# A change to a kernel

A Trainium2 kernel in raw Bass. Each change is traced through the code before it is run; then its result is given, and at the end why.

## The inputs

From the reference program:

~~~python
kernel_name = 'mk_decoder_preln_d1_seqx_r8_4b6805'
~~~

The reference program's inputs, by name, type and shape:

~~~text
x: float32 [4, 512, 128]
ctx_1024: float32 [4, 77, 128]
mask_Bx1x1xS2_bk0: bool [4, 1, 1, 77]
L0_attn_Wq: float32 [128, 128]
L0_attn_bq: float32 [128]
L0_attn_Wk: float32 [128, 128]
L0_attn_bk: float32 [128]
L0_attn_Wv: float32 [128, 128]
L0_attn_bv: float32 [128]
L0_attn_Wp: float32 [128, 128]
L0_attn_bp: float32 [128]
L0_xattn_Wq: float32 [128, 128]
L0_xattn_Wk: float32 [128, 128]
L0_xattn_Wv: float32 [128, 128]
L0_xattn_Wo: float32 [128, 128]
L0_ffn_gate_W: float32 [128, 8]
L0_ffn_gate_b: float32 [8]
L0_ffn_expert_W: float32 [8, 128, 128]
L0_ffn_expert_b: float32 [8, 128]
~~~

## The kernel

This version passes the check below. Parts that the changes do not touch are left out, as marked.

~~~python
from contextlib import ExitStack
import numpy as np
import concourse.bass as bass
from concourse import mybir
F32 = mybir.dt.float32
BF16 = mybir.dt.bfloat16
U8 = mybir.dt.uint8
ALU = mybir.AluOpType
ACT = mybir.ActivationFunctionType
X_AXIS = mybir.AxisListType.X
B, S, D, H, E = 4, 512, 128, 16, 8
DH = D // H
S2 = 77
T = S // 128
PAIRS = H // 2
GROUPS = H // 4
SCALE = float(1.0 / np.sqrt(np.float32(DH)))
MASKED = -(2.0 ** 30)
FUTURE = -3.0e38
FLOOR, LEAST_WEIGHT, TOP_K = 1e-4, 0.1, 2
LN_EPS = 1e-5
VW = DH + 1
STEP, SLOT = 8, 64
MASK_ROW, MAX_ROW, ROWS = 6, 62, 64
Q_PARTS = (0, 0, 0, 1, 1, 2)
K_PARTS = (0, 1, 2, 0, 1, 0)
STACK_DMAS = len(Q_PARTS)
TILE = 32
TILED_PEAKS = ((0, 0),)
PEAKS = [(0, (0, 1, 2, 3))] + [(1, (p, p + 1)) for p in (0, 2)] + [(t, (p,)) for t in (2, 3) for p in range(4)]
TILE_PEAKS = (((0, 0), (1, 128)), ((2, 0),), ((3, 0),))
XPEAKS = [(n, min(n + 6, T * PAIRS)) for n in range(0, T * PAIRS, 6)]
SCORES = ([[(0, j, 0)] for j in range(4)]
          + [[(0, j, 3), (128, j, 1)] for j in range(4)]
          + [[(0, j, 2), (256, j + 2, 2)] for j in (0, 1)])
PROB_PLACE = {(kt, j): (u, col) for u, unit in enumerate(SCORES) for col, j, kt in unit}
VALUES = [((0,), 1), ((1, 3), 3), ((2,), 4)]
SCORE_PAIRS = len(SCORES) // 2
XPROBS = 6
BANKS, CAUSAL_BANKS = 8, (6, 7)
SUMMED_BY_DVE = ((B - 1, 1), (B - 1, 3))
BOTH = "peak", "xpeak", "scores", "xscores"
ACT_COPY, DVE_COPY, POOL_PASS = ("act", 0.48, 0.17), ("dve", 0.61, 0.13), ("pool", 1.15, 0.1)
COSTS = {
# ... lines 45 to 49 left out
    "split_q": (0, (ACT_COPY, POOL_PASS)), "split_k": (0, (ACT_COPY, POOL_PASS)), "split_xq": (0, (ACT_COPY, POOL_PASS)),
    "split_peaks": (0, (("dve", 0.85, 0.1),)), "turn_peaks": (0.22, (("act", 0.5, 0.1), ("act", 1.25, 1.2))),
    "split_xpeaks": (0, (("dve", 0.85, 0.1),)), "turn_xpeaks": (0.22, (("act", 0.5, 0.1), ("act", 1.25, 1.2))),
    "take_mix": (0, (ACT_COPY,)), "mix": (0.43, (("dve", 0.62, 0.1),)),
    "turn_mix": (0.43, (ACT_COPY,)), "add_attention": (0.87, (("dve", 0.75, 0.13),)),
    "xvalues": (0.86, (ACT_COPY,)), "xmix": (0.43, (("dve", 0.62, 0.1),)),
    "gate": (0.25, (("dve", 0.75, 0.1), ("act", 0.25, 0.1))), "choose": (0, (("dve", 4.6, 0.1),)),
    "turn_gate": (0.07, (("act", 0.22, 0.1),)), "expert_bias": (0.25, (DVE_COPY,)), "expert": (0.86, (DVE_COPY,)),
    "sum_experts": (0, (("pool", 2.9, 0.1),)),
# ... lines 59 to 61 left out
LATENCY, HOP, SWITCH, ISSUE, LAND = 0.22, 0.05, 0.0, 0.645, 1.9
WINDOW, BUSY, COLD, FILLER, FILL = 3.413, 1.34, 0.5, 0.216, 0.7
DRAIN, FORCE, CHILL = 0.09, 0, 0
BIAS = ((0.0,) * 4,) * 8
AHEAD = {'peak': 4, 'tile_peak': 3, 'xpeak': 2, 'scores': 2, 'xscores': 5, 'expert': 5}
ORDER = ('scores', 'experts', 'cross', 'scale', 'peaks', 'prepare', 'attend', 'context')
def cost(step):
    kind, b, k = step
    if kind == "peak":
        t, heads = PEAKS[k[1]]
        n = len(heads)
        return n * (t + 3) * 128 / 2400, (("dve", 0.1 + 2 * n * (t + 1) * 128 / 960, 0.1),)
    if kind == "tile_peak":
        return (1.9, 1.3, 1.4)[k[1]], (("dve", (0.56, 0.47, 0.61)[k[1]], 0.1),)
    if kind == "xpeak":
        n = XPEAKS[k][1] - XPEAKS[k][0]
        return 0.036 * n, (("dve", 0.1 + 0.16 * n, 0.1),)
    if kind == "scores":
        return 0.22, (("act", 0.94, 0.13), ("pool", 0.6, 0.05))
    if kind == "xscores":
        return 0.22, (("act", 0.94, 0.13),)
    if kind == "values":
        return (0.86, 0.86, 0.43)[k[1]], ()
    return COSTS[kind]
def tile_of(step):
    kind, _, k = step
    if kind == "tile_peak":
        return 32, (k[2],)
    if kind in BOTH:
        return 64, (0, 1, 2, 3)
    return 16 if kind in ("values", "xvalues") else 128, (0, 1, 2, 3)
def chains():
    def norm(b, n):
        return [("ln_stats", b, n), ("ln_norm", b, n), ("turn_x", b, n)]
    c = {name: [] for name in ORDER}
    for b in range(B):
        c["prepare"] += norm(b, 0)
        if (b, 0) in TILED_PEAKS:
            c["prepare"] += [("project_kt", b, 0), ("project_qt", b, 0)]
        c["prepare"] += [("project_q", b, 0), ("project_k", b, 0), ("split_q", b, 0), ("split_k", b, 0),
                         ("project_v", b, 0)]
        if b == 0:
            c["context"] += [("context_keys", 0, 0), ("split_context", 0, 0)] + [("context_values", n, 0) for n in range(B)]
        for f in range(2):
            if (b, f) in TILED_PEAKS:
                c["peaks"] += [("tile_peak", b, (2 * f + g, i, j)) for g in range(2) for i in range(len(TILE_PEAKS))
                               for j in range(4)]
            else:
                c["peaks"] += [("peak", b, (f, u)) for u in range(len(PEAKS))]
            c["peaks"] += [("split_peaks", b, f), ("turn_peaks", b, f)]
        for g in range(GROUPS):
            c["scores"] += [("scores", b, (g, u)) for u in range(SCORE_PAIRS)]
            c["attend"] += [("values", b, (g, v)) for v in range(len(VALUES))] + [("take_mix", b, g), ("mix", b, g)]
        c["scale"] += [("turn_mix", b, 0), ("add_attention", b, 0)] + norm(b, 1)
        c["scale"] += [("project_xq", b, 0), ("split_xq", b, 0)] + [("xpeak", b, u) for u in range(len(XPEAKS))]
        c["scale"] += [("split_xpeaks", b, 0), ("turn_xpeaks", b, 0)]
        c["cross"] += [("xscores", b, n) for n in range(XPROBS // 2)]
        for g in range(GROUPS):
            c["cross"] += [("xvalues", b, g)] + [("xscores", b, n) for n in (2 * g + 3,) if n < PAIRS]
            c["cross"] += [("xmix", b, g)] + [("xscores", b, n) for n in (2 * g + 4,) if n < PAIRS]
        c["cross"] += [("turn_mix", b, 1), ("add_attention", b, 1)]
        c["experts"] += norm(b, 2) + [("gate", b, 0), ("choose", b, 0)] + [("expert", b, u) for u in range(3)]
        c["experts"] += [("turn_gate", b, 0), ("expert_bias", b, 0), ("sum_experts", b, 0)]
        for u in range(3, 2 * T):
            c["experts"] += [("expert", b, u)] + [("sum_experts", b, u // 2)] * (u % 2)
        c["experts"] += [("store", b, 0)]
    return c
def last_peak(b, f):
    return ("tile_peak", b, (2 * f + 1, len(TILE_PEAKS) - 1, 3)) if (b, f) in TILED_PEAKS else ("peak", b, (f, len(PEAKS) - 1))
def values_of(n, v=2):
    return "values", n // 4, (n % 4, v)
def xvalues_before(b, pair):
    n = H * b + 2 * pair - XPROBS
    return [("xvalues", *divmod(n // 4, 4))] if n >= 0 else []
def needs(step):
    kind, b, k = step
    free = [values_of(4 * (b - 2) + 3)] * (b >= 2)
    n = {"ln_norm": lambda: [("ln_stats", b, k)],
         "turn_x": lambda: [("ln_norm", b, k)],
         "project_kt": lambda: [("turn_x", b, 0)],
         "project_qt": lambda: [("turn_x", b, 0)],
         "project_q": lambda: [("turn_x", b, 0)] + [("stacked", b - 1, "q")] * (b > 0) + free,
         "project_k": lambda: [("turn_x", b, 0)] + [("stacked", b - 1, "k")] * (b > 0) + free,
         "project_v": lambda: [("turn_x", b, 0)] + free,
         "split_q": lambda: [("project_q", b, 0)],
         "split_k": lambda: [("project_k", b, 0)],
         "split_xq": lambda: [("project_xq", b, 0)],
         "tile_peak": lambda: [("project_kt", b, 0), ("queries", b, k[0])],
         "peak": lambda: [("stacked", b, "q"), ("stacked", b, "k")],
         "split_peaks": lambda: [last_peak(b, k)],
         "turn_peaks": lambda: [("split_peaks", b, k)] + [("scores", b - 1, (2 * k, 0))] * (b > 0),
         "scores": lambda: [("turn_peaks", b, k[0] // 2), ("stacked", b, "q"), ("stacked", b, "k")] + (
             [values_of(4 * b + k[0] - 2)] if 4 * b + k[0] >= 2 else []),
         "values": lambda: [("project_v", b, 0), ("scores", b, (k[0], (1, 3, 4)[k[1]]))] + (
             [("take_mix", *divmod(4 * b + k[0] - 1, 4))] if k[1] == 0 and 4 * b + k[0] else []),
         "take_mix": lambda: [("values", b, (k, 2))],
         "mix": lambda: [("take_mix", b, k)] + [("turn_mix", b - 1, 0)] * (k == 0 and b > 0),
         "turn_mix": lambda: [("xmix" if k else "mix", b, 3)],
         "add_attention": lambda: [("turn_mix", b, k)],
         "ln_stats": lambda: [("add_attention", b, k - 1)] * (k > 0),
         "project_xq": lambda: [("turn_x", b, 1)] + ([("stacked", b - 1, "x")] if b else [("stacked", -1, "x")]),
         "xpeak": lambda: [("stacked", b, "x"), ("stacked", -1, "x")],
         "split_xpeaks": lambda: [("xpeak", b, len(XPEAKS) - 1)],
         "turn_xpeaks": lambda: [("split_xpeaks", b, 0)],
         "xscores": lambda: [("turn_xpeaks", b, 0)] + xvalues_before(b, k),
         "xvalues": lambda: [("xscores", b, 2 * k + 1), ("context_values", b, 0)],
         "xmix": lambda: [("xvalues", b, k)] + [("turn_mix", b - 1, 1)] * (k == 0 and b > 0),
         "gate": lambda: [("turn_x", b, 2)],
         "choose": lambda: [("gate", b, 0)],
         "expert": lambda: [("turn_x", b, 2), ("choose", b, 0)],
         "turn_gate": lambda: [("choose", b, 0)],
         "expert_bias": lambda: [("turn_gate", b, 0)],
         "sum_experts": lambda: [("expert", b, 2 * k + 1), ("expert_bias", b, 0)],
         "split_context": lambda: [("context_keys", 0, 0), ("split_k", 0, 0)],
         "context_keys": lambda: [("split_k", 0, 0)],
         "store": lambda: [("sum_experts", b, 3)]}
    return n.get(kind, lambda: [])()
STACKS = {"split_q": ("q", 3, 2, 1), "split_k": ("k", 3, 2, 1), "split_xq": ("x", 3, 2, 1), "split_context": ("x", 3, 2, 1)}
def plan():
    left = {name: list(steps) for name, steps in chains().items()}
    free = dict.fromkeys(("act", "dve", "pool", "dma"), 0.0)
    tiles, issue, mode = [0.0] * 4, 3.0, None
    bank_free, bank_uses, fulls = [0.0] * BANKS, [(i, 0) for i in range(BANKS)], [0] * BANKS
    takes = [0] * BANKS
    for i in CAUSAL_BANKS:
        bank_free[i] = 8.0
    done, begun, place, steps, norms, turned = {}, {}, {}, [], [], set()
    before, full, taken = {}, {}, {}
# ... lines 190 to 193 left out
    def clock(t):
        n = int(t / WINDOW)
        for m in range(len(clocks), n + 1):
            clocks[m] = 1.0 if m and activity.get(m - 1, 0.0) >= 1.28 else COLD
        return clocks[n]
    def run(start, full, share):
        t, todo = start, full
        while todo > 1e-9:
            rate, n = clock(t), int(t / WINDOW)
            edge = (n + 1) * WINDOW + 1e-6
            part = min(todo, (edge - t) * rate)
            activity[n] = activity.get(n, 0.0) + part * share
            t, todo = t + part / rate, todo - part
        recent.append((start, t, full * share))
        return t
    def lately(t):
        total = 0.0
        for a, b, w in recent[-60:]:
            if b > t - WINDOW and a < t:
                total += w * (min(b, t) - max(a, t - WINDOW)) / max(b - a, 1e-6)
        return total
    def has_bank(step):
        return cost(step)[0] and not (step[0] == "values" and step[2][1])
    def free_at(step):
        if step[0] in BOTH:
            return [max(bank_free[i:i + 2]) for i in range(BANKS - 1)]
        return bank_free
    while any(left.values()):
        best = None
        for rank, name in enumerate(ORDER):
            if not left[name]:
                continue
            step = left[name][0]
            kind, b = step[0:2]
            if any(x not in done for x in needs(step)):
                continue
            if kind == "ln_norm" and len(norms) > 1 and norms[-2] not in turned:
                continue
            pe = cost(step)[0]
            start = max([loaded.get(step, 0.0)] + [done[x] for x in needs(step)])
            switch = False
            if pe:
# ... lines 236 to 239 left out
                    start = max(start, min(free_at(step)))
                if kind in AHEAD and len(ahead[kind]) >= AHEAD[kind]:
                    start = max(start, ahead[kind][-AHEAD[kind]])
            key = (start + SWITCH * switch + BIAS[rank][b], rank)
            if best is None or key < best[0]:
                best = (key, start, name, step, switch)
        _, start, name, step, switch = best
        kind, b, k = step
        pe, work = cost(step)
        left[name].pop(0)
# ... lines 250 to 274 left out
        for engine, busy, lag in work:
# ... lines 276 to 285 left out
        if kind in STACKS:
# ... lines 287 to 293 left out
        if pe:
            if has_bank(step):
                frees, both = free_at(step), kind in BOTH
                fit = [i for i in range(len(frees)) if frees[i] <= start]
                def crowd(i):
                    return sum(0 <= n < BANKS and bank_free[n] <= start for n in ((i - 1, i + 2) if both else (i - 1, i + 1)))
                i = min(fit, key=lambda i: (crowd(i), -frees[i])) if fit else min(range(len(frees)), key=lambda i: frees[i])
                held = range(i, i + 2) if both else (i,)
                place[step], before[step] = i, tuple(sorted({bank_uses[n] for n in held}))
                fulls[i] += 2 if both else 1
                takes[i] += 1
                full[step], taken[step] = fulls[i], takes[i]
                for n in held:
                    bank_uses[n] = i, takes[i]
                    bank_free[n] = t + HOP if kind != "values" else 1e9
                    if kind in ("project_q", "project_k", "project_xq"):
                        bank_free[n] = made[1] + 2 * HOP
                    elif kind in ("turn_peaks", "turn_xpeaks"):
                        bank_free[n] = made[0] + 2 * HOP
                    elif kind == "scores":
                        bank_free[n] = made[0] + 2 * HOP
            elif kind == "values":
                first = ("values", b, (k[0], 0))
                place[step], full[step], taken[step] = place[first], full[first], taken[first]
        if kind == "take_mix":
            bank_free[place[("values", b, (k, 0))]] = t
        if kind in AHEAD:
            ahead[kind].append(t)
        if kind == "ln_norm":
# ... lines 323 to 326 left out
SCHEDULE, PLACE, BEFORE, FULL, TAKEN = plan()
def uses(*kinds):
    return {x: n + 1 for n, x in enumerate(x for x in SCHEDULE if x[0] in kinds)}
STATS = uses("ln_stats")
NORM = uses("ln_norm")
NORMS = list(NORM)
def decoder_layer(nc, x, ctx_t, mask, wq, bq, wk, bk, wq_t, bq_t, wk_t, bk_t, wv, bv, wp, bp, xwq, xwk,
                  xwv, xwo,
                  gate_w, gate_b, expert_w, expert_b, out):
    with ExitStack() as stack:
        def sb(name, shape, dt=F32):
            return stack.enter_context(nc.sbuf_tensor(name, shape, dt))
        def sem(name):
            return stack.enter_context(nc.semaphore(name))
        banks = stack.enter_context(nc.psum_tensor("banks", [128, BANKS, 512], F32))
# ... lines 342 to 356 left out
        rank = sb("rank", [128, T, E])
# ... lines 358 to 375 left out
        full = {n: sb(f"full_{n}", [D, S]) for n in kinds}
        parts = {n: sb(f"parts_{n}", [D, 3, S], BF16) for n in kinds}
        q_stack = sb("q_stack", [128, 2, PAIRS, S], BF16)
        k_stack = sb("k_stack", [128, 2, PAIRS, S], BF16)
        xq_stack = sb("xq_stack", [128, PAIRS, S], BF16)
        xk_stack = sb("xk_stack", [128, PAIRS, B * S2], BF16)
        v_s = sb("v_s", [128, 2, T, H, VW])
        xv_s = sb("xv_s", [128, B, H, VW])
        peaks = sb("peaks", [128, 2, T, 4, 2])
        peak_rest = sb("peak_rest", [128, 2, T, 4, 2])
        peak_parts = sb("peak_parts", [128, 2, T, 2, 2, 4], BF16)
# ... lines 387 to 391 left out
        probs = sb("probs", [128, 2, 10, 512])
        xprobs = sb("xprobs", [128, XPROBS, 512])
        mix_t = sb("mix_t", [128, 2, 512])
        share = sb("share", [128, 2, 2, T, 4])
        mixed = sb("mixed", [128, 2, T, D])
        mixed_t = sb("mixed_t", [D, 2, S])
        g = {n: sb(f"g_{n}", [128, T, E]) for n in
# ... lines 399 to 414 left out
        cleared, cleared_by_dve, cleared_by_act = sem("cleared"), sem("cleared_by_dve"), sem("cleared_by_act")
# ... lines 416 to 427 left out
        stacked = {n: [sem(f"stacked_{n}{i}") for i in range(2)] for n in kinds}
# ... lines 429 to 436 left out
        dve_chain, pool_chain = sem("dve_chain"), sem("pool_chain")
        block = stack.enter_context(nc.Block())
        FIRST = [(wk_ts[:], wk_t), (wq_ts[:], wq_t), (bk_ts[:], bk_t), (bq_ts[:], bq_t)]
        SECOND = [(wq_s[:], wq), (bq_s[:], bq), (wk_s[:], wk), (bk_s[:], bk)]
        FOR_V = [(wv_s[:], wv), (bv_s[:], bv.partition_broadcast(128))]
        REST = [(xwk_s[:], xwk), (ctx_s[:], ctx_t), (mask_s[:], mask.partition_broadcast(128)), (xwv_s[:], xwv),
# ... lines 443 to 445 left out
        CLEARED = ["zeros", "ones_b", "minus_half", "ident", "spread_slot", "ident_b", "causal", "v_s", "xk_stack", "xv_s",
                   "expert_b_s", "rank"]
        N_XK = STACK_DMAS + 1 + 1 + 2
        PROJECTED = {"project_q": "q", "project_k": "k", "project_xq": "x"}
        SPLIT = {"split_q": "q", "split_k": "k", "split_xq": "x"}
        def wait_cleared(eng, name):
            eng.wait_ge(cleared, CLEARED.index(name) + 1)
        def wide(a):
            return a[:].unsqueeze(2).broadcast_to([128, T, E])
        def bank_of(step, s=0):
            return banks[:, PLACE[step] + s]
        def both_banks(step):
            return banks[:, PLACE[step]:PLACE[step] + 2]
        def full_of(step):
            return bank_full[PLACE[step]]
        def taken_of(step):
            return bank_taken[PLACE[step]]
        def wait_full(eng, step):
            eng.wait_ge(full_of(step), FULL[step])
        def wait_taken(eng, step):
            eng.wait_ge(taken_of(step), TAKEN[step])
        def summed_by_pool(n):
            return sum(divmod(m, T) not in SUMMED_BY_DVE for m in range(n))
        def lane(a, j):
            return a[TILE * j:TILE * j + TILE]
        def in_slot(a, s, rows=ROWS):
            return a[SLOT * s:SLOT * s + rows]
# ... lines 473 to 485 left out
            def stack_free(b):
                if b >= 2:
                    wait_full(sp, values_of(4 * (b - 2) + 3))
            def copy_rows(n, nth, of, stack, cols, done):
                for part, ready in enumerate((high_ready[n], middle_ready[n], low_ready[n])):
                    sp.wait_ge(ready, nth)
                    for i in range(len(of)):
                        if of[i] == part:
                            sp.dma_start(stack[i:128:STEP], parts[n][:, part, 0:cols]).then_inc(done, 16)
# ... lines 495 to 536 left out
        def _(pool):
            gp = nc.gpsimd
            chain = [0]
            def link(ins):
                chain[0] += 1
                ins.then_inc(pool_chain, 1)
                pool.wait_ge(pool_chain, chain[0])
            def clear(buffer):
                v = buffer[:] if buffer.dtype == F32 else buffer[:].bitcast(F32)
                return gp.memset(v, 0.0)
# ... lines 547 to 560 left out
            for step in SCHEDULE:
# ... lines 562 to 564 left out
                    pool.wait_ge(var_ready, STATS[step])
                    gp.tensor_tensor(rstd[:, n], var[:, n], minus_half[:], ALU.pow).then_inc(rstd_ready, 1)
                elif kind == "turn_x" and (b, k) == (0, 0):
                    wait_taken(pool, step)
                    gp.memset(v_s[:, :, :, :, DH:DH + 1], 1.0).then_inc(cleared, 1)
                elif kind in PROJECTED:
                    n = PROJECTED[kind]
                    wait_taken(pool, step)
                    gp.tensor_tensor(full[n][:], full[n][:], parts[n][:, 0], ALU.subtract).then_inc(rest_ready[n], 1)
                elif kind in SPLIT:
# ... lines 575 to 577 left out
                    if kind == "split_k" and b == 0:
                        clear(xq_stack)
                        clear(xk_stack).then_inc(cleared, 1)
                        gp.memset(xv_s[:, :, :, DH:DH + 1], 1.0).then_inc(cleared, 1)
                        clear(expert_b_s).then_inc(cleared, 1)
                        for e in range(E):
                            last = gp.memset(rank[:, :, e:e + 1], float(E - e))
# ... lines 585 to 618 left out
        def _(act):
            ac = nc.scalar
            def clear_queries(i):
                v = q_stack[:, i].rearrange("p a q -> p (a q)").bitcast(F32)
                ac.copy(v, zeros[:].broadcast_to([128, PAIRS * S // 2])).then_inc(cleared_by_act, 1)
# ... lines 624 to 628 left out
            for step in SCHEDULE:
                kind, b, k = step
                if kind == "context_values":
                    wait_full(act, step)
                    if b == 0:
                        wait_cleared(act, "xv_s")
                    ac.copy(xv_s[0:S2, b, :, 0:DH], bank_of(step)[0:S2, 0:D].rearrange("p (h d) -> p h d", h=H)
                            ).then_inc(taken_of(step), 1)
                elif kind == "turn_x":
                    wait_full(act, step)
# ... lines 639 to 713 left out
                    ac.activation(xprobs[0:S2, n % XPROBS:n % XPROBS + 2, :], both_banks(step)[0:S2], ACT.Exp, scale=SCALE
                                  ).then_inc(taken_of(step), 1)
                elif kind == "take_mix":
                    values = ("values", b, (k, 0))
                    wait_full(act, values)
                    if k or b:
                        wait_full(act, ("mix", b, k - 1) if k else ("mix", b - 1, 3))
                    ac.copy(mix_t[:, 0], bank_of(values)).then_inc(taken_of(values), 1)
                elif kind == "xvalues":
                    wait_full(act, step)
                    if k or b:
                        wait_full(act, ("xmix", b, k - 1) if k else ("xmix", b - 1, 3))
                    ac.copy(mix_t[:, 1], bank_of(step)).then_inc(taken_of(step), 1)
                elif kind == "turn_mix":
                    wait_full(act, step)
# ... lines 729 to 736 left out
        def _(dve):
            ve = nc.vector
            chain = [0]
            def link(ins):
                chain[0] += 1
                ins.then_inc(dve_chain, 1)
                dve.wait_ge(dve_chain, chain[0])
# ... lines 744 to 751 left out
            for step in SCHEDULE:
# ... lines 753 to 788 left out
                elif kind == "project_v":
                    if b == 0:
                        dve.wait_ge(v_loaded, 16 * len(FOR_V))
                    if b >= 2:
                        wait_full(dve, values_of(4 * (b - 2) + 3))
                    wait_full(dve, step)
                    ve.tensor_tensor(v_s[:, b % 2, :, :, 0:DH], bank_of(step).rearrange("p (t h d) -> p t h d", t=T, h=H),
                                     bv_s[:].rearrange("p (h d) -> p h d", h=H).unsqueeze(1).broadcast_to([128, T, H, DH]),
                                     ALU.add).then_inc(taken_of(step), 1)
                elif kind == "peak":
# ... lines 799 to 836 left out
                elif kind in ("mix", "xmix"):
                    i = int(kind == "xmix")
                    wait_full(dve, step)
                    ps = bank_of(step).rearrange("p (t j c) -> p t j c", t=T, j=4)
                    if k == 0 and b:
                        wait_full(dve, ("turn_mix", b - 1, i))
                    link(ve.reciprocal(share[:, i, k % 2], ps[:, :, :, DH]))
                    ve.tensor_tensor(mixed[:, i, :, 32 * k:32 * k + 32].rearrange("p t (j d) -> p t j d", j=4),
                                     ps[:, :, :, 0:DH], share[:, i, k % 2].unsqueeze(3).broadcast_to([128, T, 4, DH]),
                                     ALU.mult).then_inc(taken_of(step), 1)
                elif kind == "add_attention":
                    st = state[:, b].rearrange("p t d -> p (t d)")
# ... lines 849 to 864 left out
                    link(ve.tensor_tensor(g["scores"][:], bank_of(step)[:, 0:T * E].rearrange("p (t e) -> p t e", t=T),
                                          gate_b_s[:].unsqueeze(1).broadcast_to([128, T, E]), ALU.add))
                    ve.tensor_scalar(g["scores"][:], g["scores"][:], FLOOR, None, ALU.max).then_inc(taken_of(step), 1)
# ... lines 868 to 875 left out
                    link(ve.tensor_reduce(g1["sum"][:], g["exp"][:], X_AXIS, ALU.add))
# ... lines 877 to 914 left out
        def _(pe):
            te = nc.tensor
            def bank_free(step):
                for i, n in BEFORE[step]:
                    if n:
                        pe.wait_ge(bank_taken[i], n)
                    elif i in CAUSAL_BANKS:
                        pe.wait_ge(causal_ready, 2)
            def product(weight, moving, step, tiles=False):
                bank_free(step)
                if not tiles:
                    last = te.matmul(bank_of(step), weight[:], moving, start=True, stop=True)
                else:
                    cols = weight.shape[-1]
                    for t in range(T):
                        last = te.matmul(bank_of(step)[:, cols * t:cols * t + cols], moving[:, 128 * t:128 * t + 128],
                                         weight[:], start=True, stop=True)
                last.then_inc(full_of(step), 1)
            def turn(src, step):
                bank_free(step)
                for t in range(T):
                    last = te.transpose(bank_of(step)[:, 128 * t:128 * t + 128], src(t), ident[:])
                last.then_inc(full_of(step), 1)
# ... lines 938 to 948 left out
            for step in SCHEDULE:
# ... lines 950 to 1084 left out
                elif kind == "values":
                    grp, v = k
                    tiles, u = VALUES[v]
                    pe.wait_ge(causal_done, 5 * (4 * b + grp) + u + 1)
                    if v == 0:
                        if b == 0 and grp == 0:
                            wait_cleared(pe, "v_s")
                        wait_taken(pe, ("project_v", b, 0))
                        bank_free(step)
                    for kt in tiles:
                        for j in range(4):
                            slot, col = PROB_PLACE[(kt, j)]
                            last = te.matmul(bank_of(step)[32 * j:32 * j + VW, 128 * kt:S], v_s[:, b % 2, kt, 4 * grp + j],
                                             probs[:, grp % 2, slot, col:col + S - 128 * kt],
                                             start=(kt == 0), stop=(kt == 2), skip_group_check=True)
                    if v == 2:
                        last.then_inc(full_of(step), 1)
                elif kind == "xscores":
# ... lines 1103 to 1108 left out
                elif kind == "xvalues":
                    for pair in (2 * k, 2 * k + 1):
                        wait_taken(pe, ("xscores", b, pair))
                    if b == 0 and k == 0:
                        wait_taken(pe, ("context_values", B - 1, 0))
                    bank_free(step)
                    for j in range(4):
                        last = te.matmul(bank_of(step)[32 * j:32 * j + VW, :], xv_s[0:S2, b, 4 * k + j],
                                         xprobs[0:S2, (H * b + 4 * k + j) % XPROBS], start=True, stop=True)
                    last.then_inc(full_of(step), 1)
                elif kind in ("mix", "xmix"):
                    i = int(kind == "xmix")
                    wait_taken(pe, ("xvalues", b, k) if i else ("values", b, (k, 0)))
                    turn(lambda t: mix_t[:, i, 128 * t:128 * t + 128], step)
                elif kind == "turn_mix":
                    wait_taken(pe, ("xmix" if k else "mix", b, 3))
                    turn(lambda t: mixed[:, k, t], step)
                elif kind == "add_attention":
                    wait_taken(pe, ("turn_mix", b, k))
# ... lines 1128 to 1147 left out
def kernel(**inputs):
# ... lines 1149 to 1151 left out
    def by_slot(w):
        return w.reshape(*w.shape[:-1], PAIRS, 2, DH).swapaxes(-3, -2).swapaxes(-2, -1).reshape(w.shape)
    def by_tile(w):
        return w.reshape(*w.shape[:-1], GROUPS, 4, DH).swapaxes(-3, -2).reshape(w.shape)
    arrays = {
        "x": a["x"],
        "ctx_t": a["ctx_1024"].transpose(2, 0, 1).reshape(D, B * S2),
        "mask": a["mask_Bx1x1xS2_bk0"].reshape(B * S2),
        "wq": by_slot(a["L0_attn_Wq"]), "bq": by_slot(a["L0_attn_bq"]).reshape(D, 1),
        "wk": by_slot(a["L0_attn_Wk"]), "bk": by_slot(a["L0_attn_bk"]).reshape(D, 1),
        "wq_t": by_tile(a["L0_attn_Wq"]), "bq_t": by_tile(a["L0_attn_bq"]).reshape(D, 1),
        "wk_t": by_tile(a["L0_attn_Wk"]), "bk_t": by_tile(a["L0_attn_bk"]).reshape(D, 1),
        "wv": a["L0_attn_Wv"], "bv": a["L0_attn_bv"],
        "wp": a["L0_attn_Wp"], "bp": a["L0_attn_bp"],
        "xwq": by_slot(a["L0_xattn_Wq"].T), "xwk": by_slot(a["L0_xattn_Wk"].T),
        "xwv": a["L0_xattn_Wv"].T, "xwo": a["L0_xattn_Wo"].T,
        "gate_w": a["L0_ffn_gate_W"], "gate_b": a["L0_ffn_gate_b"],
        "expert_w": a["L0_ffn_expert_W"], "expert_b": a["L0_ffn_expert_b"],
    }
    arrays = {k: np.ascontiguousarray(v) for k, v in arrays.items()}
    nc = bacc.Bacc("TRN2", target_bir_lowering=False, num_devices=1)
    args = [nc.dram_tensor(f"in_{k}", v.shape, mybir.dt.from_np(v.dtype), kind="ExternalInput").ap()
            for k, v in arrays.items()]
    out = nc.dram_tensor("out", (B, S, D), F32, kind="ExternalOutput").ap()
# ... lines 1176 to 1180 left out
~~~

## The check

Each version is built for the chip and then run in the instruction-level simulator with its race detector on. The run must end, and the outputs must be finite and agree with the reference within bounds. A version can fail by a data race, a semaphore race, a deadlock, NaN or inf, wrong values, a read of memory that it has not written, or a refusal by the build. The simulator fills memory that was never written with NaN and refuses most reads of bytes that still belong to an earlier tile. The race detector takes semaphore waits and drains, with what follows from them, as order. Queue order serves between TensorE's matmuls and transposes, except in the row-tile case below; on another engine it does not order a compute instruction's write after an earlier compute instruction's read, whatever the distance. It also counts as data races, when nothing orders them, two engines on one PSUM bank and 32-partition quadrant, reads included; two matmuls from different row tiles of one tiling mode into one bank and quadrant; and two Pool instructions in which different Q7 cores both read or both write the same 16 partitions, the cores being counted from each operand's start partition. A wait on an engine's compute instruction covers its earlier compute instructions. Most reads of SBUF or PSUM bytes last written under another tensor's name are refused, padding included.

## Change 1, to the kernel above

~~~diff
--- before.py
+++ after.py
@@ -50,9 +50,9 @@
     "split_q": (0, (ACT_COPY, POOL_PASS)), "split_k": (0, (ACT_COPY, POOL_PASS)), "split_xq": (0, (ACT_COPY, POOL_PASS)),
     "split_peaks": (0, (("dve", 0.85, 0.1),)), "turn_peaks": (0.22, (("act", 0.5, 0.1), ("act", 1.25, 1.2))),
     "split_xpeaks": (0, (("dve", 0.85, 0.1),)), "turn_xpeaks": (0.22, (("act", 0.5, 0.1), ("act", 1.25, 1.2))),
-    "take_mix": (0, (ACT_COPY,)), "mix": (0.43, (("dve", 0.62, 0.1),)),
+    "take_mix": (0, (ACT_COPY,)), "mix": (0.43, (("dve", 0.75, 0.1),)),
     "turn_mix": (0.43, (ACT_COPY,)), "add_attention": (0.87, (("dve", 0.75, 0.13),)),
-    "xvalues": (0.86, (ACT_COPY,)), "xmix": (0.43, (("dve", 0.62, 0.1),)),
+    "xmix": (0.43, (("dve", 0.75, 0.1),)),
     "gate": (0.25, (("dve", 0.75, 0.1), ("act", 0.25, 0.1))), "choose": (0, (("dve", 4.6, 0.1),)),
     "turn_gate": (0.07, (("act", 0.22, 0.1),)), "expert_bias": (0.25, (DVE_COPY,)), "expert": (0.86, (DVE_COPY,)),
     "sum_experts": (0, (("pool", 2.9, 0.1),)),
@@ -62,7 +62,8 @@
 LATENCY, HOP, SWITCH, ISSUE, LAND = 0.22, 0.05, 0.0, 0.645, 1.9
 WINDOW, BUSY, COLD, FILLER, FILL = 3.413, 1.34, 0.5, 0.216, 0.7
 DRAIN, FORCE, CHILL = 0.09, 0, 0
-BIAS = ((0.0,) * 4,) * 8
+SLACK, LEAD, LATER, STEEP = 0.3, 0.8, 0.0, 0.0
+GAIN = {"cross": 1.0, "context": 1.0, "scale": 1.0, "peaks": 1.0, "experts": 1.0, "prepare": 1.0, "scores": 1.0, "attend": 1.0}
 AHEAD = {'peak': 4, 'tile_peak': 3, 'xpeak': 2, 'scores': 2, 'xscores': 5, 'expert': 5}
 ORDER = ('scores', 'experts', 'cross', 'scale', 'peaks', 'prepare', 'attend', 'context')
 def cost(step):
@@ -82,6 +83,8 @@
         return 0.22, (("act", 0.94, 0.13),)
     if kind == "values":
         return (0.86, 0.86, 0.43)[k[1]], ()
+    if kind == "xvalues":
+        return 0.86, (ACT_COPY,) * (k % 2)
     return COSTS[kind]
 def tile_of(step):
     kind, _, k = step
@@ -111,14 +114,15 @@
             c["peaks"] += [("split_peaks", b, f), ("turn_peaks", b, f)]
         for g in range(GROUPS):
             c["scores"] += [("scores", b, (g, u)) for u in range(SCORE_PAIRS)]
-            c["attend"] += [("values", b, (g, v)) for v in range(len(VALUES))] + [("take_mix", b, g), ("mix", b, g)]
+            c["attend"] += [("values", b, (g, v)) for v in range(len(VALUES))]
+            c["attend"] += [("take_mix", b, g // 2), ("mix", b, g // 2)] * (g % 2)
         c["scale"] += [("turn_mix", b, 0), ("add_attention", b, 0)] + norm(b, 1)
         c["scale"] += [("project_xq", b, 0), ("split_xq", b, 0)] + [("xpeak", b, u) for u in range(len(XPEAKS))]
         c["scale"] += [("split_xpeaks", b, 0), ("turn_xpeaks", b, 0)]
         c["cross"] += [("xscores", b, n) for n in range(XPROBS // 2)]
         for g in range(GROUPS):
             c["cross"] += [("xvalues", b, g)] + [("xscores", b, n) for n in (2 * g + 3,) if n < PAIRS]
-            c["cross"] += [("xmix", b, g)] + [("xscores", b, n) for n in (2 * g + 4,) if n < PAIRS]
+            c["cross"] += [("xmix", b, g // 2)] * (g % 2) + [("xscores", b, n) for n in (2 * g + 4,) if n < PAIRS]
         c["cross"] += [("turn_mix", b, 1), ("add_attention", b, 1)]
         c["experts"] += norm(b, 2) + [("gate", b, 0), ("choose", b, 0)] + [("expert", b, u) for u in range(3)]
         c["experts"] += [("turn_gate", b, 0), ("expert_bias", b, 0), ("sum_experts", b, 0)]
@@ -145,7 +149,7 @@
          "project_v": lambda: [("turn_x", b, 0)] + free,
          "split_q": lambda: [("project_q", b, 0)],
          "split_k": lambda: [("project_k", b, 0)],
-         "split_xq": lambda: [("project_xq", b, 0)],
+         "split_xq": lambda: [("project_xq", b, 0)] + [("xvalues", b - 1, 3)] * (b > 0),
          "tile_peak": lambda: [("project_kt", b, 0), ("queries", b, k[0])],
          "peak": lambda: [("stacked", b, "q"), ("stacked", b, "k")],
          "split_peaks": lambda: [last_peak(b, k)],
@@ -153,10 +157,10 @@
          "scores": lambda: [("turn_peaks", b, k[0] // 2), ("stacked", b, "q"), ("stacked", b, "k")] + (
              [values_of(4 * b + k[0] - 2)] if 4 * b + k[0] >= 2 else []),
          "values": lambda: [("project_v", b, 0), ("scores", b, (k[0], (1, 3, 4)[k[1]]))] + (
-             [("take_mix", *divmod(4 * b + k[0] - 1, 4))] if k[1] == 0 and 4 * b + k[0] else []),
-         "take_mix": lambda: [("values", b, (k, 2))],
+             [("take_mix", *divmod(2 * b + k[0] // 2 - 1, 2))] if k[1] == 0 and k[0] % 2 == 0 and 4 * b + k[0] else []),
+         "take_mix": lambda: [("values", b, (2 * k + 1, 2))],
          "mix": lambda: [("take_mix", b, k)] + [("turn_mix", b - 1, 0)] * (k == 0 and b > 0),
-         "turn_mix": lambda: [("xmix" if k else "mix", b, 3)],
+         "turn_mix": lambda: [("xmix" if k else "mix", b, 1)],
          "add_attention": lambda: [("turn_mix", b, k)],
          "ln_stats": lambda: [("add_attention", b, k - 1)] * (k > 0),
          "project_xq": lambda: [("turn_x", b, 1)] + ([("stacked", b - 1, "x")] if b else [("stacked", -1, "x")]),
@@ -165,7 +169,7 @@
          "turn_xpeaks": lambda: [("split_xpeaks", b, 0)],
          "xscores": lambda: [("turn_xpeaks", b, 0)] + xvalues_before(b, k),
          "xvalues": lambda: [("xscores", b, 2 * k + 1), ("context_values", b, 0)],
-         "xmix": lambda: [("xvalues", b, k)] + [("turn_mix", b - 1, 1)] * (k == 0 and b > 0),
+         "xmix": lambda: [("xvalues", b, 2 * k + 1)] + [("turn_mix", b - 1, 1)] * (k == 0 and b > 0),
          "gate": lambda: [("turn_x", b, 2)],
          "choose": lambda: [("gate", b, 0)],
          "expert": lambda: [("turn_x", b, 2), ("choose", b, 0)],
@@ -177,6 +181,28 @@
          "store": lambda: [("sum_experts", b, 3)]}
     return n.get(kind, lambda: [])()
 STACKS = {"split_q": ("q", 3, 2, 1), "split_k": ("k", 3, 2, 1), "split_xq": ("x", 3, 2, 1), "split_context": ("x", 3, 2, 1)}
+def remaining(chains):
+    follow, length = {}, {}
+    for steps in chains.values():
+        for n, step in enumerate(steps):
+            for x in needs(step):
+                if x[0] == "stacked":
+                    x = ({"q": "split_q", "k": "split_k", "x": "split_xq"}[x[2]], x[1], 0) if x[1] >= 0 else ("split_context", 0, 0)
+                elif x[0] == "queries":
+                    x = ("project_qt", x[1], 0)
+                follow.setdefault(x, []).append(step)
+            if n + 1 < len(steps) and steps[n + 1][1] == step[1]:
+                follow.setdefault(step, []).append(steps[n + 1])
+    def measure(step):
+        if step not in length:
+            pe, work = cost(step)
+            length[step] = pe + sum(busy + lag for _, busy, lag in work) + (6.0 if step[0] in STACKS else 0.0) + max(
+                (measure(x) for x in follow.get(step, ())), default=0.0)
+        return length[step]
+    for steps in chains.values():
+        for step in reversed(steps):
+            measure(step)
+    return length
 def plan():
     left = {name: list(steps) for name, steps in chains().items()}
     free = dict.fromkeys(("act", "dve", "pool", "dma"), 0.0)
@@ -213,14 +239,16 @@
                 total += w * (min(b, t) - max(a, t - WINDOW)) / max(b - a, 1e-6)
         return total
     def has_bank(step):
-        return cost(step)[0] and not (step[0] == "values" and step[2][1])
+        return cost(step)[0] and not (step[0] == "values" and (step[2][1] or step[2][0] % 2)) and not (
+            step[0] == "xvalues" and step[2] % 2)
     def free_at(step):
         if step[0] in BOTH:
             return [max(bank_free[i:i + 2]) for i in range(BANKS - 1)]
         return bank_free
+    weight = remaining(chains())
     while any(left.values()):
-        best = None
-        for rank, name in enumerate(ORDER):
+        ready = []
+        for name in ORDER:
             if not left[name]:
                 continue
             step = left[name][0]
@@ -229,7 +257,7 @@
                 continue
             if kind == "ln_norm" and len(norms) > 1 and norms[-2] not in turned:
                 continue
-            pe = cost(step)[0]
+            pe, work = cost(step)
             start = max([loaded.get(step, 0.0)] + [done[x] for x in needs(step)])
             switch = False
             if pe:
@@ -240,10 +268,10 @@
                     start = max(start, min(free_at(step)))
                 if kind in AHEAD and len(ahead[kind]) >= AHEAD[kind]:
                     start = max(start, ahead[kind][-AHEAD[kind]])
-            key = (start + SWITCH * switch + BIAS[rank][b], rank)
-            if best is None or key < best[0]:
-                best = (key, start, name, step, switch)
-        _, start, name, step, switch = best
+            due = max(start, free[work[0][0]] - (pe + LEAD if pe else 0)) if work else start
+            ready.append((due, weight[step] * GAIN[name] + LATER * b, start, name, step, switch))
+        first = min(ready)[0]
+        _, _, start, name, step, switch = max((r for r in ready if r[0] <= first + SLACK), key=lambda r: r[1] - STEEP * r[0])
         kind, b, k = step
         pe, work = cost(step)
         left[name].pop(0)
@@ -300,23 +328,26 @@
                 i = min(fit, key=lambda i: (crowd(i), -frees[i])) if fit else min(range(len(frees)), key=lambda i: frees[i])
                 held = range(i, i + 2) if both else (i,)
                 place[step], before[step] = i, tuple(sorted({bank_uses[n] for n in held}))
-                fulls[i] += 2 if both else 1
+                fulls[i] += 2 if both or kind in ("values", "xvalues") else 1
                 takes[i] += 1
-                full[step], taken[step] = fulls[i], takes[i]
+                full[step], taken[step] = fulls[i] - (kind in ("values", "xvalues")), takes[i]
                 for n in held:
                     bank_uses[n] = i, takes[i]
-                    bank_free[n] = t + HOP if kind != "values" else 1e9
+                    bank_free[n] = t + HOP if kind not in ("values", "xvalues") else 1e9
                     if kind in ("project_q", "project_k", "project_xq"):
                         bank_free[n] = made[1] + 2 * HOP
                     elif kind in ("turn_peaks", "turn_xpeaks"):
                         bank_free[n] = made[0] + 2 * HOP
                     elif kind == "scores":
                         bank_free[n] = made[0] + 2 * HOP
-            elif kind == "values":
-                first = ("values", b, (k[0], 0))
-                place[step], full[step], taken[step] = place[first], full[first], taken[first]
+            else:
+                group = k[0] if kind == "values" else k
+                first = ("values", b, (group - group % 2, 0)) if kind == "values" else ("xvalues", b, group - group % 2)
+                place[step], full[step], taken[step] = place[first], full[first] + group % 2, taken[first]
+                if kind == "xvalues":
+                    bank_free[place[step]] = t + HOP
         if kind == "take_mix":
-            bank_free[place[("values", b, (k, 0))]] = t
+            bank_free[place[("values", b, (2 * k, 0))]] = t
         if kind in AHEAD:
             ahead[kind].append(t)
         if kind == "ln_norm":
@@ -379,8 +410,8 @@
         k_stack = sb("k_stack", [128, 2, PAIRS, S], BF16)
         xq_stack = sb("xq_stack", [128, PAIRS, S], BF16)
         xk_stack = sb("xk_stack", [128, PAIRS, B * S2], BF16)
-        v_s = sb("v_s", [128, 2, T, H, VW])
-        xv_s = sb("xv_s", [128, B, H, VW])
+        v_s = sb("v_s", [128, 2, T, VW + 2 * H * VW])
+        xv_s = sb("xv_s", [128, B, VW + 2 * H * VW])
         peaks = sb("peaks", [128, 2, T, 4, 2])
         peak_rest = sb("peak_rest", [128, 2, T, 4, 2])
         peak_parts = sb("peak_parts", [128, 2, T, 2, 2, 4], BF16)
@@ -392,7 +423,7 @@
         probs = sb("probs", [128, 2, 10, 512])
         xprobs = sb("xprobs", [128, XPROBS, 512])
         mix_t = sb("mix_t", [128, 2, 512])
-        share = sb("share", [128, 2, 2, T, 4])
+        share = sb("share", [128, 2, 2, T * 4, 2])
         mixed = sb("mixed", [128, 2, T, D])
         mixed_t = sb("mixed_t", [D, 2, S])
         g = {n: sb(f"g_{n}", [128, T, E]) for n in
@@ -466,6 +497,13 @@
             eng.wait_ge(taken_of(step), TAKEN[step])
         def summed_by_pool(n):
             return sum(divmod(m, T) not in SUMMED_BY_DVE for m in range(n))
+        def heads_of(b):
+            return v_s[:, b % 2, :, VW:].rearrange("p t (h c) -> p t h c", c=2 * VW)
+        def context_heads_of(b):
+            return xv_s[0:S2, b, VW:].rearrange("p (h c) -> p h c", c=2 * VW)
+        def padded(a, h):
+            start = 2 * VW * h + VW * (1 - h // 4 % 2)
+            return a[:, start:start + 2 * VW]
         def lane(a, j):
             return a[TILE * j:TILE * j + TILE]
         def in_slot(a, s, rows=ROWS):
@@ -565,8 +603,8 @@
                     pool.wait_ge(var_ready, STATS[step])
                     gp.tensor_tensor(rstd[:, n], var[:, n], minus_half[:], ALU.pow).then_inc(rstd_ready, 1)
                 elif kind == "turn_x" and (b, k) == (0, 0):
-                    wait_taken(pool, step)
-                    gp.memset(v_s[:, :, :, :, DH:DH + 1], 1.0).then_inc(cleared, 1)
+                    link(gp.memset(v_s[:], 0.0))
+                    gp.memset(v_s[:, :, :, VW + DH::2 * VW], 1.0).then_inc(cleared, 1)
                 elif kind in PROJECTED:
                     n = PROJECTED[kind]
                     wait_taken(pool, step)
@@ -578,7 +616,8 @@
                     if kind == "split_k" and b == 0:
                         clear(xq_stack)
                         clear(xk_stack).then_inc(cleared, 1)
-                        gp.memset(xv_s[:, :, :, DH:DH + 1], 1.0).then_inc(cleared, 1)
+                        link(gp.memset(xv_s[:], 0.0))
+                        gp.memset(xv_s[:, :, VW + DH::2 * VW], 1.0).then_inc(cleared, 1)
                         clear(expert_b_s).then_inc(cleared, 1)
                         for e in range(E):
                             last = gp.memset(rank[:, :, e:e + 1], float(E - e))
@@ -632,7 +671,7 @@
                     wait_full(act, step)
                     if b == 0:
                         wait_cleared(act, "xv_s")
-                    ac.copy(xv_s[0:S2, b, :, 0:DH], bank_of(step)[0:S2, 0:D].rearrange("p (h d) -> p h d", h=H)
+                    ac.copy(context_heads_of(b)[:, :, 0:DH], bank_of(step)[0:S2, 0:D].rearrange("p (h d) -> p h d", h=H)
                             ).then_inc(taken_of(step), 1)
                 elif kind == "turn_x":
                     wait_full(act, step)
@@ -714,15 +753,15 @@
                     ac.activation(xprobs[0:S2, n % XPROBS:n % XPROBS + 2, :], both_banks(step)[0:S2], ACT.Exp, scale=SCALE
                                   ).then_inc(taken_of(step), 1)
                 elif kind == "take_mix":
-                    values = ("values", b, (k, 0))
+                    values = ("values", b, (2 * k + 1, 2))
                     wait_full(act, values)
                     if k or b:
-                        wait_full(act, ("mix", b, k - 1) if k else ("mix", b - 1, 3))
+                        wait_full(act, ("mix", b, 0) if k else ("mix", b - 1, 1))
                     ac.copy(mix_t[:, 0], bank_of(values)).then_inc(taken_of(values), 1)
-                elif kind == "xvalues":
+                elif kind == "xvalues" and k % 2:
                     wait_full(act, step)
-                    if k or b:
-                        wait_full(act, ("xmix", b, k - 1) if k else ("xmix", b - 1, 3))
+                    if k > 1 or b:
+                        wait_full(act, ("xmix", b, 0) if k > 1 else ("xmix", b - 1, 1))
                     ac.copy(mix_t[:, 1], bank_of(step)).then_inc(taken_of(step), 1)
                 elif kind == "turn_mix":
                     wait_full(act, step)
@@ -789,10 +828,11 @@
                 elif kind == "project_v":
                     if b == 0:
                         dve.wait_ge(v_loaded, 16 * len(FOR_V))
+                        wait_cleared(dve, "v_s")
                     if b >= 2:
                         wait_full(dve, values_of(4 * (b - 2) + 3))
                     wait_full(dve, step)
-                    ve.tensor_tensor(v_s[:, b % 2, :, :, 0:DH], bank_of(step).rearrange("p (t h d) -> p t h d", t=T, h=H),
+                    ve.tensor_tensor(heads_of(b)[:, :, :, 0:DH], bank_of(step).rearrange("p (t h d) -> p t h d", t=T, h=H),
                                      bv_s[:].rearrange("p (h d) -> p h d", h=H).unsqueeze(1).broadcast_to([128, T, H, DH]),
                                      ALU.add).then_inc(taken_of(step), 1)
                 elif kind == "peak":
@@ -837,12 +877,12 @@
                 elif kind in ("mix", "xmix"):
                     i = int(kind == "xmix")
                     wait_full(dve, step)
-                    ps = bank_of(step).rearrange("p (t j c) -> p t j c", t=T, j=4)
+                    ps = bank_of(step).rearrange("p (n c) -> p n c", c=32)[:, :, 0:2 * VW].rearrange("p n (g d) -> p n g d", g=2)
                     if k == 0 and b:
                         wait_full(dve, ("turn_mix", b - 1, i))
                     link(ve.reciprocal(share[:, i, k % 2], ps[:, :, :, DH]))
-                    ve.tensor_tensor(mixed[:, i, :, 32 * k:32 * k + 32].rearrange("p t (j d) -> p t j d", j=4),
-                                     ps[:, :, :, 0:DH], share[:, i, k % 2].unsqueeze(3).broadcast_to([128, T, 4, DH]),
+                    ve.tensor_tensor(mixed[:, i].rearrange("p t (j g d) -> p (t j) g d", j=4, d=DH)[:, :, 2 * k:2 * k + 2],
+                                     ps[:, :, :, 0:DH], share[:, i, k % 2].unsqueeze(3).broadcast_to([128, T * 4, 2, DH]),
                                      ALU.mult).then_inc(taken_of(step), 1)
                 elif kind == "add_attention":
                     st = state[:, b].rearrange("p t d -> p (t d)")
@@ -1086,7 +1126,7 @@
                     grp, v = k
                     tiles, u = VALUES[v]
                     pe.wait_ge(causal_done, 5 * (4 * b + grp) + u + 1)
-                    if v == 0:
+                    if v == 0 and grp % 2 == 0:
                         if b == 0 and grp == 0:
                             wait_cleared(pe, "v_s")
                         wait_taken(pe, ("project_v", b, 0))
@@ -1094,9 +1134,9 @@
                     for kt in tiles:
                         for j in range(4):
                             slot, col = PROB_PLACE[(kt, j)]
-                            last = te.matmul(bank_of(step)[32 * j:32 * j + VW, 128 * kt:S], v_s[:, b % 2, kt, 4 * grp + j],
-                                             probs[:, grp % 2, slot, col:col + S - 128 * kt],
-                                             start=(kt == 0), stop=(kt == 2), skip_group_check=True)
+                            last = te.matmul(bank_of(step)[32 * j:32 * j + 2 * VW, 128 * kt:S], padded(v_s[:, b % 2, kt], 4 * grp + j),
+                                             probs[:, grp % 2, slot, col:col + S - 128 * kt], start=(kt == 0 and grp % 2 == 0),
+                                             stop=(kt == 2 and grp % 2 == 1), skip_group_check=True)
                     if v == 2:
                         last.then_inc(full_of(step), 1)
                 elif kind == "xscores":
@@ -1111,17 +1151,19 @@
                         wait_taken(pe, ("xscores", b, pair))
                     if b == 0 and k == 0:
                         wait_taken(pe, ("context_values", B - 1, 0))
-                    bank_free(step)
+                    if k % 2 == 0:
+                        bank_free(step)
                     for j in range(4):
-                        last = te.matmul(bank_of(step)[32 * j:32 * j + VW, :], xv_s[0:S2, b, 4 * k + j],
-                                         xprobs[0:S2, (H * b + 4 * k + j) % XPROBS], start=True, stop=True)
+                        last = te.matmul(bank_of(step)[32 * j:32 * j + 2 * VW, :], padded(xv_s[0:S2, b], 4 * k + j),
+                                         xprobs[0:S2, (H * b + 4 * k + j) % XPROBS], start=(k % 2 == 0), stop=(k % 2 == 1),
+                                         skip_group_check=True)
                     last.then_inc(full_of(step), 1)
                 elif kind in ("mix", "xmix"):
                     i = int(kind == "xmix")
-                    wait_taken(pe, ("xvalues", b, k) if i else ("values", b, (k, 0)))
+                    wait_taken(pe, ("xvalues", b, 2 * k + 1) if i else ("values", b, (2 * k + 1, 2)))
                     turn(lambda t: mix_t[:, i, 128 * t:128 * t + 128], step)
                 elif kind == "turn_mix":
-                    wait_taken(pe, ("xmix" if k else "mix", b, 3))
+                    wait_taken(pe, ("xmix" if k else "mix", b, 1))
                     turn(lambda t: mixed[:, k, t], step)
                 elif kind == "add_attention":
                     wait_taken(pe, ("turn_mix", b, k))
@@ -1153,6 +1195,8 @@
         return w.reshape(*w.shape[:-1], PAIRS, 2, DH).swapaxes(-3, -2).swapaxes(-2, -1).reshape(w.shape)
     def by_tile(w):
         return w.reshape(*w.shape[:-1], GROUPS, 4, DH).swapaxes(-3, -2).reshape(w.shape)
+    def by_mix(w):
+        return w.reshape(2, 2, 4, DH, D).transpose(2, 0, 1, 3, 4).reshape(D, D)
     arrays = {
         "x": a["x"],
         "ctx_t": a["ctx_1024"].transpose(2, 0, 1).reshape(D, B * S2),
@@ -1162,9 +1206,9 @@
         "wq_t": by_tile(a["L0_attn_Wq"]), "bq_t": by_tile(a["L0_attn_bq"]).reshape(D, 1),
         "wk_t": by_tile(a["L0_attn_Wk"]), "bk_t": by_tile(a["L0_attn_bk"]).reshape(D, 1),
         "wv": a["L0_attn_Wv"], "bv": a["L0_attn_bv"],
-        "wp": a["L0_attn_Wp"], "bp": a["L0_attn_bp"],
+        "wp": by_mix(a["L0_attn_Wp"]), "bp": a["L0_attn_bp"],
         "xwq": by_slot(a["L0_xattn_Wq"].T), "xwk": by_slot(a["L0_xattn_Wk"].T),
-        "xwv": a["L0_xattn_Wv"].T, "xwo": a["L0_xattn_Wo"].T,
+        "xwv": a["L0_xattn_Wv"].T, "xwo": by_mix(a["L0_xattn_Wo"].T),
         "gate_w": a["L0_ffn_gate_W"], "gate_b": a["L0_ffn_gate_b"],
         "expert_w": a["L0_ffn_expert_W"], "expert_b": a["L0_ffn_expert_b"],
     }
~~~

### Trace

1. Hunks in order.
- COSTS changes mix and xmix. The xvalues cost moves into `cost`, with ACT work only for odd k. BIAS gives way to SLACK, LEAD, LATER, STEEP and GAIN.
- `chains` emits take_mix, mix and xmix once per two groups. `needs` is re-indexed, and split_xq gains `("xvalues", b - 1, 3)`.
- `remaining` is new, and the selection rule in `plan` changes. `has_bank`, `fulls`, `full`, `taken` and `bank_free` change for values and xvalues.
- `v_s` and `xv_s` become padded rows of 297 floats. `share` is reshaped. `heads_of`, `context_heads_of` and `padded` are new.
- Pool zero-fills before the ones and drops one wait. ACT writes context heads and copies per pair of groups. DVE waits for `v_s` and reads a new mix layout.
- PE matmuls have 18 columns with start and stop spanning two groups. Wp and Wo rows go through `by_mix`.

2. Padding arithmetic. VW = 9, and a row has 9 + 288 = 297 floats. Head h has data at 9+18h .. 17+18h and zeros in the nine floats on either side. `padded` for h=0 starts at 9, giving [data, zeros]. For h=4, 72 + 0 gives floats 72..89: zeros 72..80, then data 81..89. For h=11 (group 2) it starts at 207, which is its data. For h=15 it starts at 270 and ends at 287, inside 297. The ones slice `VW + DH::2 * VW` is 17, 35, ..., 287, sixteen elements, each the ninth of a data block. The layout agrees.

3. Who writes those bytes first? Pool does `link(gp.memset(v_s[:], 0.0))`, waits on its own chain, writes the ones and increments `cleared`. DVE now has `wait_cleared(dve, "v_s")` before project_v of b=0 writes the heads, so zeroing cannot wipe the data. PE waits on cleared and on project_v. The removed `wait_taken(pool, step)` protected nothing in `v_s`, and its absence only lets Pool start earlier. Pool reaches this at turn_x (0,0), before project_v, so DVE's wait is met. The increment keeps its position in CLEARED.

4. `xv_s`: the linked zero fill, the ones and then the increment all come at split_k of b=0, after xk_stack's, matching CLEARED. ACT waits on "xv_s" before its first copy. PE waits for `("context_values", B - 1, 0)`, which carries ACT's earlier copies and the clearing. Rows 0:77 are read, and all 128 were filled.

5. Bank bookkeeping for values. Take a bank with fulls=10 and takes=6. At (b,(0,0)) fulls becomes 12, full=11 and taken=7. Steps (0,1) and (0,2) take 11+0. Steps (1,0..2) take 11+1=12. PE increments only at v == 2, so group 0 gives 11 and group 1 gives 12. take_mix waits 12 through `("values", b, (2 * k + 1, 2))`, copies, and increments taken to 7. PE's mix waits 7. For groups 2 and 3, `first` is (2,0), and the same sums hold. `values_of(4b+0)` waits 11, which is exact for the probs reuse.

6. For xvalues, even k reserves two fulls and odd k reads full+1. Both increment full, and only odd k is taken, once. Could another step enter the bank between them? bank_free is 1e9 until odd k sets `t + HOP`. Values does likewise until take_mix. At most two banks are held at once, because the chain is sequential and values (even,0) needs the earlier take_mix. Eight banks minus two always leave an adjacent pair. No intruder is placed.

7. Accumulation. Even group, kt=0: start=True, partitions 32j..32j+17, columns 0:512, so all bits of quadrant j's bank are cleared and set again. The Trainium skill page on PSUM puts the zero region at bank by quadrant, so the four j do not disturb each other. kt=1, 3 and 2 add. The odd group uses start=False throughout and adds data to partitions 9..17 and zeros to 0..8. xvalues does the same with start on even k only. Tiles differ only by column group, with the full row span (K=128 or 77), so the row-tile conflict does not arise.

8. ACT copies all 128 bank partitions, so 32j+18..31 carry old contents. Previously 9..31 did. Are they ever unwritten after replanning? Values b=0 follows the peaks and two-bank scores. Whether every bank has had a full write by then rests on `plan` and PE lines left out. The unwritten area is now smaller, and DVE reads only columns 0:18 of each 32 after the transpose.

9. The mix read. After the transposes, column 128t+32j+c gives n=4t+j and c=9g+d. `ps[:, :, :, DH]` is [128,16,2], equal to `share[:, i, k % 2]`. The output view has (t j) stride 32 (4·32=128, so it merges), then g stride 8 and d; slice 2k:2k+2 is [16,2,8]. Column 32j+8·group+d holds head 4·group+j. `by_mix` reshapes rows as (k,g,j,d) and transposes them to (j,k,g,d), which matches. Wo is transposed before the permutation, so its input rows are the ones permuted.

10. Reuse hazards. mix_t[:,0] is rewritten after full of mix (b,0) or (b-1,1), and mix_t[:,1] likewise. `k > 1 or b` skips only k=1 at b=0, the first such copy. mixed keeps the turn_mix b-1 wait at k==0. share[i,0] is rewritten one batch later. Between lies k=1's linked reciprocal, issued after k=0's multiply, and its wait covers that read. share[i,1] is likewise followed by the next k=0 link.

11. Schedule progress. Values (2,0) needs take_mix divmod(2b,2)=(b,0), and (0,0) needs (b-1,1). Both lie earlier in the chain. Scores group 2 needs values group 0 and group 3 needs group 1, with no cycle. Cross order: xvalues1 needs xscores 3, which comes before it; xscores5 needs xvalues1; xscores7 needs xvalues2. All precede. split_xq b needs xvalues (b-1,3), and cross b-1 never needs scale b.

12. `remaining` recurses through `follow`. Measuring in reverse and memoizing keeps the depth to a few hundred frames at most. Every mapped name is a real step, and the edges are acyclic. `due` reads work[0] only when work exists. Even xvalues has none. Ties in `min(ready)` resolve on names.

13. Space: v_s 4608 to 9504 B and xv_s 2304 to 4752 B, about 7.2 KiB more per partition. The printed large buffers (probs 40960, the q and k stacks 32768, xprobs 12288 and so on) total well under the roughly 208 KiB usable, though the full total is not printed. The largest operands have three free dims, and matmul outputs start at 32j.

14. Weighing. No printed line gives a fault. The riskiest new access is the cross-group accumulation with start=False, closed by the bank hold of 1e9 and the shared `place[first]`. The remaining risk sits in left-out lines under the new order. The forecast is a pass.

Verdict before the run: it passes the check (chance of passing: 85 in 100).

### Result

The version passed the check.

## Why change 1 passed

A near version failed with a data race:

~~~text
RaceCondition: Single-core race (core 0)
WRITE(v_s) without proper synchronization with prior op WRITE(v_s) which is Pool instruction #17, but this WRITE is only synchronized with Pool instructions through #16.
Prior Instruction I-250 :  PL Memset out=[dt.float32@v_s_set:[[2376, 128], [1, 2376]]] mode=Const constant=0  update:S[pool_chain]++1
Current Instruction I-1278 : DVE TensorTensor wait:S[bank_full1]>=5 out=[dt.float32@v_s_set+9:[[2376, 128], [297, 4], [18, 16], [1, 8]]] in=[dt.float32@banks_set+512:[[4096, 128], [1, 512]], dt.float32@bv_s_set:[[128, 128], [0, 4], [1, 128]]] op=AluOpType.add  update:S[bank_taken1]++1
~~~

From that version to this one:

~~~diff
--- before.py
+++ after.py
@@ -829,4 +829,5 @@
                     if b == 0:
                         dve.wait_ge(v_loaded, 16 * len(FOR_V))
+                        wait_cleared(dve, "v_s")
                     if b >= 2:
                         wait_full(dve, values_of(4 * (b - 2) + 3))
~~~

The most exposed place is the new zero fill of `v_s`. The passing kernel had Pool write only `DH:DH + 1` of each head and DVE write `0:DH`. Those bytes are disjoint, so DVE needed no wait on Pool there. The change adds `link(gp.memset(v_s[:], 0.0))`, which covers all 2376 floats of each partition, including every byte that project_v later writes through `heads_of(b)[:, :, :, 0:DH]`.

`link` makes only Pool wait. PE's `wait_cleared(pe, "v_s")` orders only the reads. DVE's own order comes from the added `wait_cleared(dve, "v_s")` in the b == 0 branch. The increment on the following ones memset comes after the linked fill, so the wait covers both.

The near version lacks just that line. Its message names the pair: the Pool Memset I-250 over `[1, 2376]` and the DVE TensorTensor I-1278 at offset 9 with `[297, 4], [18, 16], [1, 8]`. DVE was ordered with Pool through #16, and the fill is #17. The deciding rule comes from the check and the message: two engines' writes to the same bytes need an order made by semaphore waits. The skill's overview likewise calls unsynced concurrent access to the same memory a real hazard.

The bank sharing also holds: only the even group starts accumulation, and the 1e9 hold keeps other steps out.

On a chip. No chip run of this version is shown, and a pass in the simulator leaves that open.

The trace in hindsight. The forecast was right. Step 3 decided it: it named the zero fill, DVE's write and `wait_cleared(dve, "v_s")` as what keeps the fill from wiping the data, which is exactly the line the near version lacks. Step 14 nevertheless ranked the cross-group accumulation as the riskiest access.

Recounted: rows of 297 floats, `v_s` from 4608 to 9504 B, `xv_s` from 2304 to 4752 B, full values 11 and 12 in the step 5 example.

Step 8 on old bank contents, step 13 on the space total, and step 14's remainder rested on left-out lines. The pass settles those doubts for the build and the simulator only.

To carry over. When a fill of selected columns grows to a whole buffer, list every engine that later writes any of those bytes, and check that each one waits for the fill or for something that follows from such a wait; a wait held only by the reader or by the filling engine does not by itself order another writer.
